# A change to a kernel

A Trainium2 kernel in raw Bass. Each change is traced through the code before it is run; then its result is given, and at the end why.

## The inputs

From the reference program:

~~~python
kernel_name = 'mk_pixart_resid_d2_seqx_r8_bb6ec2'
~~~

The reference program's inputs, by name, type and shape:

~~~text
x: float32 [32, 64, 128]
cond_1024: float32 [32, 128]
ctx_1024: float32 [32, 64, 128]
L0_xcond_W_attn: float32 [64, 256]
L0_xcond_b_attn: float32 [64]
L0_xcond_W_comb: float32 [128, 256]
L0_xcond_b_comb: float32 [128]
L0_xcond_W_ih: float32 [128, 128]
L0_xcond_b_ih: float32 [128]
L0_xcond_W_hh: float32 [128, 128]
L0_xcond_b_hh: float32 [128]
L0_xcond_W_out: float32 [128, 128]
L0_xcond_b_out: float32 [128]
L0_ffn_router_w: float32 [64, 128]
L0_ffn_e_bias: float32 [64]
L0_ffn_Wg: float32 [64, 128, 64]
L0_ffn_Wu: float32 [64, 128, 64]
L0_ffn_Wd: float32 [64, 64, 128]
L0_ffn_SWg: float32 [128, 128]
L0_ffn_SWu: float32 [128, 128]
L0_ffn_SWd: float32 [128, 128]
L1_xcond_attn1_wq: float32 [128, 1024]
L1_xcond_attn1_wk: float32 [128, 1024]
L1_xcond_attn1_wv: float32 [128, 1024]
L1_xcond_attn1_wo: float32 [1024, 128]
L1_xcond_attn1_bo: float32 [128]
L1_xcond_attn2_wq: float32 [128, 1024]
L1_xcond_attn2_wk: float32 [128, 1024]
L1_xcond_attn2_wv: float32 [128, 1024]
L1_xcond_attn2_wo: float32 [1024, 128]
L1_xcond_attn2_bo: float32 [128]
L1_xcond_ff_w1: float32 [128, 1024]
L1_xcond_ff_b1: float32 [1024]
L1_xcond_ff_w2: float32 [512, 128]
L1_xcond_ff_b2: float32 [128]
L1_xcond_norm1_w: float32 [128, 256]
L1_xcond_norm1_b: float32 [256]
L1_xcond_norm2_w: float32 [128, 256]
L1_xcond_norm2_b: float32 [256]
L1_xcond_norm3_w: float32 [128, 256]
L1_xcond_norm3_b: float32 [256]
L1_ffn_weight: float32 [128, 128]
L1_ffn_disha: float32 [64, 128]
~~~

## The kernel

This version passes the check below. Parts that the changes do not touch are left out, as marked.

~~~python
from contextlib import ExitStack
import concourse.bass as bass
from concourse import mybir
F32 = mybir.dt.float32
F16 = mybir.dt.float16
ALU = mybir.AluOpType
ACT = mybir.ActivationFunctionType
AX_X = mybir.AxisListType.X
P = 128
EPS = 1e-5
SPLIT = 4097.0
TAKEN = -3.0e38
IDLE_GAPS = 4
class Tally:
    def __init__(self, engine, sem, per):
        self.engine, self.sem, self.per = engine, sem, per
        self.base, self.n = 0, 0
    def round(self, k):
        assert self.n in (0, self.per), (self.n, self.per)
        self.base, self.n = k * self.per, 0
    def end(self):
        assert self.n == self.per, (self.n, self.per)
    def mark(self, ins):
        ins.then_inc(self.sem, 1)
        self.n += 1
    def settle(self, ins):
        self.mark(ins)
        self.engine.wait_ge(self.sem, self.base + self.n)
def build(nc, ins, out):
    B, T, D = ins["x"].shape
    L = ins["ctx_1024"].shape[1]
    E, _, I = ins["L0_ffn_Wg"].shape
    TL = P // B
    NT = T // TL
    CH = 4
    TPC = NT // CH
    SPC = T // CH
    CT = SPC * B
    PAIRS = E // 2
    NPAIR = B // 2
    G = 8
    GE = E // G
    TOPG = 4
    DH = 64
    H = ins["L1_xcond_attn1_wq"].shape[1] // DH
    HP = H // 2
# ... lines 47 to 49 left out
    with ctx:
        def sb(name, shape, dt=F32):
            return ctx.enter_context(nc.sbuf_tensor(name, shape, dt))
        def sem(name):
            return ctx.enter_context(nc.semaphore(name))
        ident = sb("ident", [P, P])
        ident16 = sb("ident16", [P, P], F16)
        ones_row = sb("ones_row", [1, P])
# ... lines 58 to 63 left out
        k_split, k_rsqrt, k_half, k_eps = (consts[:, i:i + 1] for i in range(4))
# ... lines 65 to 81 left out
        ctxT = sb("ctxT", [P, B * L])
        encC = sb("encC", [P, NPAIR, P])
        wg = sb("wg", [P, E, I])
        wu = sb("wu", [P, E, I])
        wd = sb("wd", [P, PAIRS, P])
# ... lines 87 to 94 stand in the diff
        b2_row = sb("b2_row", [1, P])
        norm_w = wo[0][:, 0:6, :].rearrange("p (n a) d -> p n (a d)", a=2)
        norm_b = sb("norm_b", [P, 6])
        ss = sb("ss", [P, 6, B])
        xtok = sb("xtok", [P, NT, P])
        xn = sb("xn", [P, NT, P])
        pick = xn[:, :, :].rearrange("p n d -> p (n d)").bitcast(F16).rearrange("p (n c) -> p n c", c=P)
# ... lines 102 to 107 stand in the diff
        (mean, var, den, rden, den_hi, den_lo) = (small[:, i, :] for i in range(6))
        ex = sb("ex", [P, 7, CT])
        raw_qk = wu[:, :, :].rearrange("p (a b) i -> p a (b i)", a=4)
# ... lines 111 to 114 left out
        rsum = sb("rsum", [B, 1])
# ... lines 116 to 128 left out
        stats = sb("stats", [P, TPC, 6])
        mv = sb("mv", [P, TPC, 2])
        rstd = sb("rstd", [P, TPC])
# ... lines 132 to 146 left out
        thcb = sb("thcb", [P, 2, 2, CT])
# ... lines 148 to 150 left out
        gu = ex[:, 3:5, :]
        hid = ex[:, 5:7, :]
        x2tok, a2tok = xn, cen
# ... lines 154 to 188 stand in the diff
        def bank(i):
            return ps[:, i, :]
        groups = []
# ... lines 192 to 210 left out
        N_RNN = len(groups)
# ... lines 212 to 216 left out
        for a in range(2):
            for g in range(4):
                heads = range(8 * (g // 2) + g % 2, 8 * (g // 2) + 8, 2)
# ... lines 220 to 226 stand in the diff
        N_SETUP = len(groups)
        def evacuated(eng, g):
            eng.wait_ge(s["setup_act"] if g % 2 else s["setup_dve"], g // 2 + 1)
        def width(items):
# ... lines 231 to 249 stand in the diff
            xv = ins["x"].rearrange("b (n t) d -> t b n d", t=TL)
            for tl in range(TL):
                sp.dma_start(xtok[tl * B:(tl + 1) * B, :, :], xv[tl]).then_inc(s["x_in"], 16)
            for a in range(2):
                sp.dma_start(ctx_tok[a * L:(a + 1) * L, :, :],
                             ins["ctx_1024"].rearrange("(j a) l d -> a l j d", a=2)[a]).then_inc(s["ctx_in"], 16)
# ... lines 256 to 261 stand in the diff
            evacuated(sp, N_SETUP - 1)
            evacuated(sp, N_SETUP - 2)
            sp.dma_start(wu[:, :, :], ins["L0_ffn_Wu"].rearrange("e h i -> h e i")).then_inc(s["moe_w_in"], 16)
            for a in range(2):
# ... lines 266 to 272 stand in the diff
                        sp.dma_start(wo[a][half * DH:(half + 1) * DH, t::2, :], view[half, t])\
                          .then_inc(s["att_w_in"], 16)
                sp.dma_start(bo_row[a][:, :], ins[f"L1_xcond_attn{a + 1}_bo"].unsqueeze(0)).then_inc(s["att_w_in"], 16)
            sp.dma_start(w1[:, :], ins["L1_xcond_ff_w1"]).then_inc(s["att_w_in"], 16)
            sp.dma_start(w2[:, :, :], ins["L1_xcond_ff_w2"].rearrange("(c p) n -> p c n", p=P)).then_inc(s["att_w_in"], 16)
            sp.dma_start(b1c[:, :], ins["L1_xcond_ff_b1"].rearrange("(c p) -> p c", p=P),
                         allow_slow_non_contiguous=True).then_inc(s["att_w_in"], 16)
            sp.dma_start(b2_row[:, :], ins["L1_xcond_ff_b2"].unsqueeze(0)).then_inc(s["att_w_in"], 16)
            outv = out.rearrange("b t d -> (b t) d").rearrange("(n p) d -> p n d", p=P)
            with sp.Fori(0, CH) as j:
# ... lines 283 to 289 stand in the diff
        @block.gpsimd
        def _(pool):
            chain = [0]
            def settle(ins_):
                chain[0] += 1
                ins_.then_inc(s["pool_chain"], 1)
                pool.wait_ge(s["pool_chain"], chain[0])
# ... lines 297 to 322 left out
            nc.gpsimd.memset(ones_row[:, :], 1.0).then_inc(s["consts_ready"], 2)
            pool.wait_ge(s["den0_ready"], 1)
            half_b = k_half.broadcast_to([P, NT])
            nc.gpsimd.tensor_tensor(den, var, half_b, ALU.pow).then_inc(s["den0_ready"], 1)
            def pool_chunk(k, c):
# ... lines 328 to 335 left out
                add, sub, mul = ALU.add, ALU.subtract, ALU.mult
# ... lines 337 to 344 left out
            pool.wait_ge(s["xn_ready"], 1)
# ... lines 346 to 350 left out
            pool.wait_ge(s["exact_ready"], CH * 17)
            pool.wait_ge(s["setup_ps"], N_RNN)
            settle(nc.gpsimd.memset(pick, 0.0))
            for half in range(2):
                view = pick[half * E:(half + 1) * E].rearrange("p n (a i) -> p n a i", a=2)
                nc.gpsimd.affine_select(out=view, in_=view, compare_op=ALU.not_equal, fill=1.0, base=0,
# ... lines 357 to 362 stand in the diff
                pool.wait_ge(s["stats_ready"], m + 1)
                t.settle(nc.gpsimd.tensor_tensor(rstd[:, :], mv[:, :, 1], k_eps.broadcast_to([P, TPC]), ALU.add))
                t.mark(nc.gpsimd.tensor_tensor(rstd[:, :], rstd[:, :], k_rsqrt.broadcast_to([P, TPC]), ALU.pow))
                for n in range(UNITS):
                    done = m * UNITS + n
                    pool.wait_ge(s["gu_ready"], done + 1)
                    if n < PAIRS:
                        pool.wait_ge(s["cb_ready"], m * PAIRS + n + 1)
                    if n >= 2:
                        pool.wait_ge(s["y_ready"], done - 1)
                    other = cbs[:, n % 2, :] if n < PAIRS else k_half.broadcast_to([P, CT])
                    nc.gpsimd.tensor_tensor(hid[:, n % 2, :], gu[:, n % 2, :], other, ALU.mult)\
                      .then_inc(s["hid_ready"], 1)
            stage(0)
# ... lines 377 to 396 stand in the diff
                for n in range(2):
                    pool.wait_ge(s["f_stats"], j * 2 + n + 1)
                    t.settle(nc.gpsimd.tensor_tensor(rstd[:, :], mv[:, :, 1], k_eps.broadcast_to([P, TPC]), ALU.add))
                    nc.gpsimd.tensor_tensor(rstd[:, :], rstd[:, :], k_rsqrt.broadcast_to([P, TPC]), ALU.pow)\
                      .then_inc(s["f_rstd"], 1)
        @block.scalar
        def _(act):
            for sbuf, name in ((raw_attn, "L0_xcond_W_attn"), (raw_comb, "L0_xcond_W_comb"), (raw_ih, "L0_xcond_W_ih"),
                               (raw_hh, "L0_xcond_W_hh"), (raw_out, "L0_xcond_W_out"), (raw_ffn, "L1_ffn_weight"),
                               (raw_cond, "cond_1024"), (raw_router, "L0_ffn_router_w")):
                act.dma_start(sbuf[:, :], ins[name]).then_inc(s["rnn_w_in"], 16)
            for t in range(2):
                act.dma_start(battn_row[:, t * L:(t + 1) * L], ins["L0_xcond_b_attn"].unsqueeze(0)).then_inc(s["rnn_w_in"], 16)
            act.dma_start(bout_row[:, :], ins["L0_xcond_b_out"].unsqueeze(0)).then_inc(s["rnn_w_in"], 16)
            act.dma_start(bcomb[:, :], ins["L0_xcond_b_comb"].unsqueeze(1)).then_inc(s["rnn_w_in"], 16)
            act.dma_start(b2col[:, 0:1], ins["L0_xcond_b_ih"].unsqueeze(1)).then_inc(s["rnn_w_in"], 16)
            act.dma_start(b2col[:, 1:2], ins["L0_xcond_b_hh"].unsqueeze(1)).then_inc(s["rnn_w_in"], 16)
            act.dma_start(ebias[:, :], ins["L0_ffn_e_bias"].partition_broadcast(P)).then_inc(s["rnn_w_in"], 16)
            for t in range(2):
                act.dma_start(dd[t * 64:(t + 1) * 64, :], ins["L1_ffn_disha"]).then_inc(s["norm_in"], 16)
            for n in range(3):
                act.dma_start(norm_w[:, n, :], ins[f"L1_xcond_norm{n + 1}_w"]).then_inc(s["norm_in"], 16)
            for n in range(3):
                act.dma_start(norm_b[:, 2 * n:2 * n + 2],
                              ins[f"L1_xcond_norm{n + 1}_b"].rearrange("(c p) -> p c", p=P),
                              allow_slow_non_contiguous=True).then_inc(s["norm_in"], 16)
            copy = nc.scalar.copy
# ... lines 424 to 430 stand in the diff
                                     accum_out=esum[:, :]).then_inc(s["exp_ready"], 1)
            def rnn_tanh(t, st):
                act.wait_ge(s["hn_ready"], t + 1)
                nc.scalar.activation(Hc[:, st, :], bank(7)[:, 64:64 + B], ACT.Tanh, bias=bh[:, :])\
                  .then_inc(s["h_ready"], 1)
            def xn_chunk(k):
                if not isinstance(k, int):
                    act.wait_ge(s["hn_ready"], k * SPC)
                nc.scalar.copy(xnc[:, :], xnT[:, bass.ds(k * CT, CT)]).then_inc(s["xnc_ready"], 1)
# ... lines 440 to 445 stand in the diff
                    act.wait_ge(s["router_ps"], m + 1)
                    nc.scalar.activation(ez[:, :, :], bank(0)[:, 0:TPC * E].rearrange("p (n e) -> p n e", e=E),
                                         ACT.Exp, scale=-1.0).then_inc(s["ez_ready"], 1)
                elif p == 6:
                    act.wait_ge(s["coefT_ps"], m + 1)
                    nc.scalar.copy(coefT[:, :], bank(4)[:, 0:256].bitcast(F16)).then_inc(s["coefT_ready"], 1)
            def unit(m, n):
                done = m * UNITS + n
                act.wait_ge(s["gu_ps"], done + 1)
                if n >= 2:
                    act.wait_ge(s["gu_ready"], done - 1)
                nc.scalar.activation(th[:, n % 2, :], bank(n % 2), ACT.Tanh, scale=0.5).then_inc(s["th_ready"], 1)
                if n < PAIRS:
                    act.wait_ge(s["cb_ps"], m * PAIRS + n + 1)
                    if n >= 2:
                        act.wait_ge(s["hid_ready"], done - 1)
                    nc.scalar.copy(cbs[:, n % 2, :], bank(4)).then_inc(s["cb_ready"], 1)
            def stage(k, m, recur):
                if recur:
                    xn_chunk(k)
                for gap in range(GAPS):
                    st, place = divmod(gap, IDLE_GAPS)
# ... lines 468 to 478 left out
            nc.scalar.copy(Hc[:, SPC - 1, :], condT).then_inc(s["h_ready"], 1)
            evacuated(act, N_RNN - 1)
            evacuated(act, N_RNN - 2)
            stage(0, None, True)
# ... lines 483 to 513 stand in the diff
                    nc.scalar.activation(th4[:, c, :], bank(4 + c), ACT.Gelu, bias=b1c[:, FC + c:FC + c + 1])\
                      .then_inc(s["f_gelu"], 1)
                act.wait_ge(s["f_nT2"], j + 1)
                nc.scalar.copy(xn2T[:, :], bank(5)).then_inc(s["f_n2"], 1)
        @block.vector
        def _(dve):
            V = nc.vector
            chain = [0]
            def settle(ins_):
                chain[0] += 1
                ins_.then_inc(s["dve_setup"], 1)
                dve.wait_ge(s["dve_setup"], chain[0])
            add, sub, mul = ALU.add, ALU.subtract, ALU.mult
# ... lines 527 to 550 left out
            V.tensor_scalar(small[:, 6, :], var, 1.0, None, mul).then_inc(s["den0_ready"], 1)
            dve.wait_ge(s["den0_ready"], 2)
# ... lines 553 to 574 left out
            settle(V.reciprocal(rden, den))
            V.tensor_tensor(xn[:, :, :], cen[:, :, :], rden.unsqueeze(2).broadcast_to([P, NT, P]), mul)\
# ... lines 577 to 584 stand in the diff
            settle(V.tensor_tensor(w_eff[:, :], w_T2[:, P:2 * P], dd[:, :], add))
            rt = Tally(dve, s["rnn_dve"], SPC)
            pt = Tally(dve, s["pro_dve"], 84)
            ut = Tally(dve, s["unit_dve"], UNITS)
            def rnn(t, place):
# ... lines 590 to 593 left out
                elif place == 1:
# ... lines 595 to 599 left out
                    V.tensor_tensor(eb[:, :], bank(7)[:, 0:B], ebmask[:, :], mul).then_inc(s["eb_ready"], 1)
# ... lines 601 to 604 left out
            def part(m, p):
                if p == 0:
                    dve.wait_ge(s["exact_ready"], (m + 1) * 17)
# ... lines 608 to 690 left out
            def unit(m, n):
                done = m * UNITS + n
                dve.wait_ge(s["th_ready"], done + 1)
                if n > 0:
                    dve.wait_ge(s["gu_ready"], done)
                ut.settle(V.scalar_tensor_tensor(ga[:, :], th[:, n % 2, :], 1.0, bank(n % 2), add, mul))
                if n >= 2:
                    dve.wait_ge(s["hid_ready"], done - 1)
                V.tensor_tensor(gu[:, n % 2, :], ga[:, :], bank(2 + n % 2), mul).then_inc(s["gu_ready"], 1)
            def stage(k, m, recur):
# ... lines 701 to 705 left out
                for gap in range(GAPS + 1):
                    st, place = divmod(gap, IDLE_GAPS)
# ... lines 708 to 714 left out
                if m is not None:
                    dve.wait_ge(s["gu_ready"], (m + 1) * UNITS)
                    dve.wait_ge(s["y_ready"], (m + 1) * UNITS)
                    dst = xT[:, :, bass.ds(m * SPC, SPC)].rearrange("p b t -> p t b")
                    dve.wait_ge(s["x1T_ready"], m + 1)
                    V.tensor_tensor(dst, dst, bank(5).rearrange("p (t b) -> p t b", b=B), add)\
                     .then_inc(s["x2_ready"], 1)
            stage(0, None, True)
            with dve.Fori(0, CH - 1) as m:
                stage(m + 1, m, True)
            stage(CH, CH - 1, False)
            evacuated(dve, n_norm)
# ... lines 727 to 781 stand in the diff
                a2 = a2tok[:, bass.ts(j, TPC), :]
                x2 = x2tok[:, bass.ts(j, TPC), :]
                def norm4(n, src):
                    for t in range(TPC):
                        ft.mark(V.bn_stats(stats[:, t, :], src[:, t, :]))
                    dve.wait_ge(s["f_dve"], ft.base + ft.n)
# ... lines 788 to 820 left out
        def _(pe):
            mm = nc.tensor.matmul
            need = {"rnn_w_in": 16 * 15, "ctx_in": 32, "xn_ready": 1, "qk_in": 64,
                    "norm_in": 16 * 8}
            def setup(g):
                what, items, dst, after = groups[g]
                if what != "none":
                    pe.wait_ge(s[what], need[what])
                if after is not None:
                    evacuated(pe, after)
                    evacuated(pe, after - 1)
                if g >= 8:
                    evacuated(pe, g - 8)
                for n, (col, item) in enumerate(items):
                    if item[0] == "t":
                        in_ = item[1]
                        k = in_.shape[0]
                        last = nc.tensor.transpose(bank(g % 8)[:, col:col + k], in_, ident[0:k, 0:k])
                    else:
                        last = mm(bank(g % 8)[:, col:col + item[2].shape[-1]], item[1], item[2], start=True, stop=True)
                last.then_inc(s["setup_ps"], 1)
# ... lines 842 to 903 left out
            def unit(m, n):
                done = m * UNITS + n
# ... lines 906 to 914 left out
                mm(bank(2 + n % 2), b, xn2T[:, :], start=True, stop=True).then_inc(s["gu_ps"], 1)
# ... lines 916 to 927 left out
            def stage(k, m, recur):
                kk[0] = k
                for gap in range(GAPS + 2):
                    st, place = divmod(gap, IDLE_GAPS)
# ... lines 932 to 940 left out
                if m is not None:
                    pe.wait_ge(s["x2_ready"], m + 1)
            stage(0, None, True)
            with pe.Fori(0, CH - 1) as m:
# ... lines 945 to 998 stand in the diff
                    last = nc.tensor.transpose(bank(0)[:, t * P:(t + 1) * P], xn2c[:, t, :], ident[:, :])
                last.then_inc(s["f_nT"], 1)
# ... lines 1001 to 1035 left out
~~~

## The check

Each version is built for the chip and then run in the instruction-level simulator with its race detector on. The run must end, and the outputs must be finite and agree with the reference within bounds. A version can fail by a data race, a semaphore race, a deadlock, NaN or inf, wrong values, a read of memory that it has not written, or a refusal by the build. The simulator fills memory that was never written with NaN and refuses most reads of bytes that still belong to an earlier tile.

## Change 1, to the kernel above

~~~diff
--- before.py
+++ after.py
@@ -87,8 +87,8 @@
         swg = sb("swg", [P, P])
         swu = sb("swu", [P, P])
         swd = sb("swd", [P, P])
-        M = [sb(f"M{a}", [P, H, P]) for a in range(2)]
-        wv = [sb(f"wv{a}", [P, H * DH]) for a in range(2)]
+        M = [sb(f"M{a}", [P, 2, H, P], F16) for a in range(2)]
+        wv = sb("wv", [P, 2, 2, H * DH], F16)
         wo = [sb(f"wo{a}", [P, HP, P]) for a in range(2)]
         bo_row = [sb(f"bo_row{a}", [1, P]) for a in range(2)]
         b1c = sb("b1c", [P, 2 * FC])
@@ -102,6 +102,7 @@
         cen = sb("cen", [P, NT, P])
         xnT = sb("xnT", [P, NT * P])
         xT = sb("xT", [P, B, T])
+        wv32 = xT[:, :, :].rearrange("p (a b) t -> p a (b t)", a=2)
         Hc = sb("Hc", [P, SPC, B])
         xnc = sb("xnc", [P, CT])
         small = sb("small", [P, 24, NT])
@@ -154,35 +155,42 @@
         wg_f, wu_f, wd_f = (w[:, :, :].rearrange("p a b -> p (a b)") for w in (wg, wu, wd))
         th4 = wd_f[:, 0:FC * CT].rearrange("p (c n) -> p c n", n=CT)
         hid4 = wd_f[:, FC * CT:].rearrange("p (c n) -> p c n", n=CT)
-        x2s = sb("x2s", [P, P])
-        ctxs = sb("ctxs", [P, P])
-        xin = sb("xin", [P, P])
-        r1 = sb("r1", [P, P])
-        nrm = sb("nrm", [P, P])
-        hT = sb("hT", [P, P])
-        ast = sb("ast", [P, 6])
-        amv = sb("amv", [P, 2])
-        arstd = sb("arstd", [P, 1])
-        Gs = wg_f[:, 0:2048].rearrange("p (b h q) -> p b h q", b=2, q=64)
-        Vbd = wg_f[:, 2048:4096].rearrange("p (b h d) -> p b h d", b=2, d=P)
-        Pm, Pn = (wu_f[:, i * 1024:(i + 1) * 1024].rearrange("p (b h k) -> p b h k", b=2, k=64) for i in range(2))
-        amax = sb("amax", [P, 2, HP])
-        asum = sb("asum", [P, 2, HP])
-        PT = wu_f[:, 2048:3072].rearrange("p (b r d) -> p b r d", b=2, d=P)
-        OT = wu_f[:, 3072:4096].rearrange("p (h b q) -> p h b q", b=2, q=64)
+        def stream(x, gv, pp, po):
+            g16 = gv[:, 0:2048].bitcast(F16).rearrange("p (x b h q) -> p x b h q", x=2, b=2, q=64)
+            t = {"G": g16, "V": gv[:, 2048:4096].rearrange("p (b h d) -> p b h d", b=2, d=P),
+                 "Pm": pp[:, 0:1024].rearrange("p (b h k) -> p b h k", b=2, k=64),
+                 "Pn": pp[:, 1024:2048].rearrange("p (b h k) -> p b h k", b=2, k=64),
+                 "PT": po[:, 0:1024].rearrange("p (b r d) -> p b r d", b=2, d=P),
+                 "OT": po[:, 1024:2048].rearrange("p (h b q) -> p h b q", b=2, q=64)}
+            few = thcb[:, 0 if x == "A" else 1, :, :].rearrange("p a b -> p (a b)")
+            for n, name in enumerate(("x2s", "ctx32", "xin", "r1", "nrm", "h32", "h", "c")):
+                t[name] = few[:, n * P:(n + 1) * P]
+            for name in ("h", "c"):
+                t[name] = t[name].bitcast(F16).rearrange("p (x d) -> p x d", x=2)
+            for name, n in (("st", 6), ("mv", 2), ("rstd", 1)):
+                t[name] = sb(f"{x}_{name}_sb", [P, n])
+            for name in ("amax", "asum"):
+                t[name] = sb(f"{x}_{name}_sb", [P, 2, HP])
+            t["small"] = 0 if x == "A" else 1
+            return t
+        enc_f = encC[:, :, :].rearrange("p j d -> p (j d)")
+        streams = {"A": stream("A", wg_f, wd_f[:, 0:2048], wd_f[:, 2048:4096]),
+                   "B": stream("B", wu_f, xnT, enc_f)}
         ps = ctx.enter_context(nc.psum_tensor("ps", [P, 8, 512], F32))
         s = {n: sem(n) for n in (
             "consts_ready", "waited_apart", "pick_ready", "x_in", "rnn_w_in", "ctx_in", "moe_w_in", "att_w_in", "qk_in", "norm_in", "out_stored",
-            "setup_ps", "setup_dve", "setup_act", "dve_setup", "den0_ready", "den_ready", "xn_ready", "pool_chain", "exact_ready",
+            "setup_ps", "setup_dve", "setup_act", "split_hi", "dve_setup", "den0_ready", "den_ready", "xn_ready", "pool_chain", "exact_ready",
             "xnc_ready", "logits_ready", "nmax_ready", "exp_ready", "diag_ready", "eT_ready", "eb_ready",
             "comb_ps_ready", "comb_ready", "hn_ready", "h_ready", "rnn_dve",
             "wout_ps", "flags_ready", "cnt_ready", "stats_ready", "rstd_ready", "norm_ready", "tr_ready",
             "x1T_ready", "xn2T_ready", "router_ps", "ez_ready", "coef_ready", "coefT_ps", "coefT_ready",
             "pro_dve", "gu_ps", "cb_ps", "th_ready", "cb_ready", "gu_ready", "hid_ready", "y_ready", "x2_ready",
             "unit_dve",
-            "a_slices", "a_x2T", "a_xin", "a_stats", "a_rstd", "a_norm", "a_nT", "a_hT", "a_Gps", "a_Gdve", "a_Gact",
-            "a_Vps", "a_V", "a_Sps", "a_sub", "a_exp", "a_rsum", "a_P", "a_PTps", "a_PT", "a_Ops", "a_O",
-            "a_Wps", "a_dve", "a_pool", "vbd_zero",
+            "vbd_zero", "wv_in", "wv_split",
+            *(f"{x}_{y}" for x in "AB" for y in (
+                "slices", "ctx_split", "x2_ps", "stats", "rstd", "norm", "nT_ps", "h32", "h_hi", "h_lo", "G_ps", "G_hi", "G_lo",
+                "V_ps", "V_sb", "S_ps", "sub", "exp", "rsum", "P_ready", "PT_ps", "PT_sb", "O_ps", "O_dve", "O_act",
+                "W_ps", "done", "dve", "pool")),
             "f_stats", "f_rstd", "f_norm", "f_nT", "f_hT", "f_up", "f_gelu", "f_hid", "f_down", "f_nT2", "f_n2", "f_last", "f_dve", "f_pool", "f_out")}
         def apart(eng):
             eng.sem_inc(s["waited_apart"], 1)
@@ -220,7 +228,7 @@
                 groups.append(("none", [((h % 8 // 2) * P, ("m", big[64 * (h % 2):64 * (h % 2) + 64, 2 * a, h // 2, :],
                                                        big[64 * (h % 2):64 * (h % 2) + 64, 2 * a + 1, h // 2, :]))
                                         for h in heads],
-                               M[a][:, heads[0]:heads[-1] + 1:2, :], N_RNN + 8 - 1))
+                               (M[a], heads[0]), N_RNN + 8 - 1))
         n_norm = len(groups)
         groups.append(("norm_in", [(j * B, ("m", norm_w[:, j // 2, (j % 2) * P:(j % 2 + 1) * P], condT))
                                    for j in range(6)], ss[:, :, :].rearrange("p a b -> p (a b)"), 2))
@@ -231,19 +239,37 @@
             last, what = items[-1]
             n = what[1].shape[0] if what[0] == "t" else what[2].shape[-1]
             return last + n
-        def evac(eng, copy, g, post=None):
+        def splits(g):
+            return isinstance(groups[g][2], tuple)
+        def evac_split(dve, g):
+            m, h0 = groups[g][2]
+            hi, lo = (m[:, x, h0:h0 + 7:2, :] for x in range(2))
+            src = bank(g % 8).rearrange("p (a b) -> p a b", b=P)
+            dve.wait_ge(s["setup_ps"], g + 1)
+            nc.vector.tensor_copy(hi, src).then_inc(s["split_hi"], 1)
+            dve.wait_ge(s["split_hi"], g - N_RNN - 7)
+            nc.vector.tensor_tensor(lo, src, hi, ALU.subtract)\
+              .then_inc(s["setup_act"] if g % 2 else s["setup_dve"], 1)
+        def evac(eng, copy, g):
             need, items, dst, _ = groups[g]
             eng.wait_ge(s["setup_ps"], g + 1)
-            src = bank(g % 8)[:, 0:width(items)]
-            if len(dst.shape) == 3:
-                src = src.rearrange("p (a b) -> p a b", b=P)
-            copy(dst, src).then_inc(s["setup_act"] if g % 2 else s["setup_dve"], 1)
+            copy(dst, bank(g % 8)[:, 0:width(items)]).then_inc(s["setup_act"] if g % 2 else s["setup_dve"], 1)
         GAPS = IDLE_GAPS * SPC
         PRO = {0: 0, 1: 1, 3: 2, 5: 3, 7: 4, 9: 5, 12: 6}
         UNITS = PAIRS + 1
         U0, U1 = 13, 60
         unit_gap = [U0 + (n * (U1 - U0)) // (UNITS - 1) for n in range(UNITS)]
         units_at = {g: [n for n in range(UNITS) if unit_gap[n] == g] for g in range(GAPS + 4)}
+        ROUNDS = NPAIR // 2
+        def turns(eng, half):
+            def body(i, before):
+                for a in range(2):
+                    half(("A", i, a), ("B", i, 0) if a else before)
+                    half(("B", i, a), ("A", i, a))
+            body(0, None)
+            with eng.Fori(0, ROUNDS - 1) as j:
+                body(j + 1, ("B", j, 1))
+            half(None, ("B", ROUNDS - 1, 1))
         block = ctx.enter_context(nc.Block())
         @block.sync
         def _(sp):
@@ -256,6 +282,8 @@
             for a in range(2):
                 for j, w in enumerate(("wq", "wk")):
                     sp.dma_start(raw_qk[:, 2 * a + j, :], ins[f"L1_xcond_attn{a + 1}_{w}"]).then_inc(s["qk_in"], 16)
+            for a in range(2):
+                sp.dma_start(wv32[:, a, :], ins[f"L1_xcond_attn{a + 1}_wv"]).then_inc(s["wv_in"], 16)
             sp.dma_start(wg[:, :, :], ins["L0_ffn_Wg"].rearrange("e h i -> h e i")).then_inc(s["moe_w_in"], 16)
             for sbuf, name in ((swg, "L0_ffn_SWg"), (swu, "L0_ffn_SWu"), (swd, "L0_ffn_SWd")):
                 sp.dma_start(sbuf[:, :], ins[name]).then_inc(s["moe_w_in"], 16)
@@ -266,7 +294,6 @@
                 sp.dma_start(wd[a * I:(a + 1) * I, :, :],
                              ins["L0_ffn_Wd"].rearrange("(n a) i h -> a i n h", a=2)[a]).then_inc(s["moe_w_in"], 16)
             for a in range(2):
-                sp.dma_start(wv[a][:, :], ins[f"L1_xcond_attn{a + 1}_wv"]).then_inc(s["att_w_in"], 16)
                 for half in range(2):
                     view = ins[f"L1_xcond_attn{a + 1}_wo"].rearrange("(r A s d) n -> A s d r n", A=2, s=2, d=DH)
                     for t in range(2):
@@ -283,7 +310,7 @@
                 sp.wait_ge(s["f_out"], j + 1)
                 sp.dma_start(outv[:, bass.ts(j, TPC), :], x2tok[:, bass.ts(j, TPC), :]).then_inc(s["out_stored"], 16)
             sp.wait_ge(s["out_stored"], 16 * CH)
-        ATT_DMAS = 2 * (1 + 4 + 1) + 4
+        ATT_DMAS = 2 * (4 + 1) + 4
         RNN_DMAS = 16
         MOE_DMAS = 7
         NORM_DMAS = 6
@@ -357,6 +384,10 @@
                                         pattern=[[-2, PAIRS], [-1, 2], [0, I]], channel_multiplier=1)\
                   .then_inc(s["pick_ready"], 1)
             pool.wait_ge(s["pick_ready"], 2)
+            pool.wait_ge(s["wv_in"], 32)
+            settle(nc.gpsimd.tensor_copy(wv[:, :, 0, :], wv32))
+            nc.gpsimd.tensor_tensor(wv[:, :, 1, :], wv32, wv[:, :, 0, :], ALU.subtract).then_inc(s["wv_split"], 1)
+            pool.wait_ge(s["wv_split"], 1)
             def stage(m):
                 t = Tally(pool, s["rstd_ready"], 2)
                 t.round(m)
@@ -377,20 +408,32 @@
             with pool.Fori(0, CH - 1) as m:
                 stage(m + 1)
             pool.wait_ge(s["y_ready"], CH * UNITS)
-            nc.gpsimd.memset(Vbd[:, :, :, :], 0.0).then_inc(s["vbd_zero"], 1)
-            with pool.Fori(0, NPAIR) as i:
-                t = Tally(pool, s["a_pool"], 3)
-                t.round(i)
-                for n in range(3):
-                    pool.wait_ge(s["a_stats"], i * 3 + n + 1)
-                    t.settle(nc.gpsimd.tensor_tensor(arstd[:, :], amv[:, 1:2], k_eps, ALU.add))
-                    nc.gpsimd.tensor_tensor(arstd[:, :], arstd[:, :], k_rsqrt, ALU.pow).then_inc(s["a_rstd"], 1)
-                    if n > 0:
-                        for b in range(2):
-                            pool.wait_ge(s["a_rsum"], i * 4 + (n - 1) * 2 + b + 1)
-                            nc.gpsimd.tensor_tensor(Pn[:, b, :, :], Pm[:, b, :, :],
-                                                    asum[:, b, :].unsqueeze(2).broadcast_to([P, HP, 64]), ALU.mult)\
-                              .then_inc(s["a_P"], 1)
+            for x in "AB":
+                nc.gpsimd.memset(streams[x]["V"], 0.0).then_inc(s["vbd_zero"], 1)
+            pool.wait_ge(s["vbd_zero"], 2)
+            def half(first, last):
+                if first is None:
+                    return
+                x, i, a = first
+                t, q = streams[x], 2 * i + a
+                tally = tallies[x]
+                if a == 0:
+                    tally.round(i)
+                    pool.wait_ge(s[f"{x}_slices"], 2 * i + 2)
+                    nc.gpsimd.tensor_tensor(t["c"][:, 1, :], t["ctx32"][:, :], t["c"][:, 0, :], ALU.subtract)\
+                      .then_inc(s[f"{x}_ctx_split"], 1)
+                for n in ((0, 1) if a == 0 else (2,)):
+                    pool.wait_ge(s[f"{x}_stats"], 3 * i + n + 1)
+                    tally.settle(nc.gpsimd.tensor_tensor(t["rstd"][:, :], t["mv"][:, 1:2], k_eps, ALU.add))
+                    nc.gpsimd.tensor_tensor(t["rstd"][:, :], t["rstd"][:, :], k_rsqrt, ALU.pow)\
+                      .then_inc(s[f"{x}_rstd"], 1)
+                for b in range(2):
+                    pool.wait_ge(s[f"{x}_rsum"], 2 * q + b + 1)
+                    nc.gpsimd.tensor_tensor(t["Pn"][:, b], t["Pm"][:, b],
+                                            t["asum"][:, b, :].unsqueeze(2).broadcast_to([P, HP, 64]), ALU.mult)\
+                      .then_inc(s[f"{x}_P_ready"], 1)
+            tallies = {x: Tally(pool, s[f"{x}_pool"], 3) for x in "AB"}
+            turns(pool, half)
             with pool.Fori(0, CH) as j:
                 t = Tally(pool, s["f_pool"], 2)
                 t.round(j)
@@ -424,7 +467,8 @@
             def setup(g):
                 evac(act, copy, g)
             for g in range(1, N_SETUP, 2):
-                setup(g)
+                if not splits(g):
+                    setup(g)
             def rnn_exp(t):
                 act.wait_ge(s["nmax_ready"], t + 1)
                 nc.scalar.activation(e_sb[:, :], bank(6)[0:B, 0:2 * L], ACT.Exp, bias=nmax[:, :],
@@ -440,6 +484,7 @@
             def part(m, p):
                 if p == 3:
                     act.wait_ge(s["tr_ready"], 2 * m + 1)
+                    act.wait_ge(s["wv_split"], 1)
                     nc.scalar.copy(xT[:, :, bass.ds(m * SPC, SPC)].rearrange("p b t -> p t b"),
                                    bank(1).rearrange("p (t b) -> p t b", b=B)).then_inc(s["x1T_ready"], 1)
                 elif p == 4:
@@ -483,31 +528,48 @@
             with act.Fori(0, CH - 1) as m:
                 stage(m + 1, m, True)
             stage(CH, CH - 1, False)
-            with act.Fori(0, NPAIR) as i:
-                act.wait_ge(s["x2_ready"], CH)
-                nc.scalar.copy(x2s[:, :], xT[:, :, :].rearrange("p b t -> p (b t)")[:, bass.ts(i, P)]).then_inc(s["a_slices"], 1)
-                nc.scalar.copy(ctxs[:, :], ctxT[:, bass.ts(i, P)]).then_inc(s["a_slices"], 1)
-                act.wait_ge(s["vbd_zero"], 1)
-                for a in range(2):
-                    q = i * 2 + a
-                    for g in (1, 3):
-                        act.wait_ge(s["a_Gps"], q * 4 + g + 1)
-                        nc.scalar.copy(Gs[:, :, 4 * g:4 * g + 4, :].rearrange("p b h q -> p h b q"),
-                                       bank(2 + g).rearrange("p (h b q) -> p h b q", h=4, b=2)).then_inc(s["a_Gact"], 1)
-                    act.wait_ge(s["a_Vps"], q + 1)
+            act.wait_ge(s["x2_ready"], CH)
+            act.wait_ge(s["vbd_zero"], 2)
+            xT_f = xT[:, :, :].rearrange("p b t -> p (b t)")
+            def half(first, last):
+                if first is not None:
+                    x, i, a = first
+                    t, q = streams[x], 2 * i + a
+                    pair = i * 2 + (x == "B")
+                    if a == 0:
+                        nc.scalar.copy(t["x2s"][:, :], xT_f[:, bass.ts(pair, P)]).then_inc(s[f"{x}_slices"], 1)
+                        nc.scalar.copy(t["ctx32"][:, :], ctxT[:, bass.ts(pair, P)])
+                        nc.scalar.copy(t["c"][:, 0, :], ctxT[:, bass.ts(pair, P)]).then_inc(s[f"{x}_slices"], 1)
+                    act.wait_ge(s[f"{x}_h32"], 2 * q + 2)
+                    nc.scalar.copy(t["h"][:, 0, :], t["h32"][:, :]).then_inc(s[f"{x}_h_hi"], 1)
+                    for g in range(4):
+                        act.wait_ge(s[f"{x}_G_ps"], 4 * q + g + 1)
+                        nc.scalar.copy(t["G"][:, 0, :, 4 * g:4 * g + 4, :].rearrange("p b h q -> p h b q"),
+                                       bank(2 + g).rearrange("p (h b q) -> p h b q", h=4, b=2)).then_inc(s[f"{x}_G_hi"], 1)
+                if last is not None:
+                    y, i2, a2 = last
+                    u, r = streams[y], 2 * i2 + a2
+                    for b in range(2):
+                        act.wait_ge(s[f"{y}_PT_ps"], 2 * r + b + 1)
+                        nc.scalar.copy(u["PT"][:, b], bank(6 + b).rearrange("p (r x) -> p r x", x=P))\
+                          .then_inc(s[f"{y}_PT_sb"], 1)
+                if first is not None:
+                    act.wait_ge(s[f"{x}_V_ps"], q + 1)
                     for b in range(2):
                         for A in range(2):
-                            src = ps[64 * b:64 * b + 64, 6:8, :].rearrange("p k (r a x) -> p (k r) a x", a=2, x=2 * DH)
+                            src = ps[64 * b:64 * b + 64, 2:4, :].rearrange("p k (r a x) -> p (k r) a x", a=2, x=2 * DH)
                             nc.scalar.copy(
-                                Vbd[64 * A:64 * A + 64, b, :, 64 * A:64 * A + 64].rearrange("p (r t) x -> p r t x", t=2),
-                                src[:, :, A, :].rearrange("p r (t x) -> p r t x", t=2)).then_inc(s["a_V"], 1)
+                                t["V"][64 * A:64 * A + 64, b, :, 64 * A:64 * A + 64].rearrange("p (r t) x -> p r t x", t=2),
+                                src[:, :, A, :].rearrange("p r (t x) -> p r t x", t=2)).then_inc(s[f"{x}_V_sb"], 1)
+                if last is not None:
+                    act.wait_ge(s[f"{y}_O_ps"], 2 * r + 2)
+                    nc.scalar.copy(u["OT"][:, :, 1, :], bank(7).rearrange("p (h x) -> p h x", x=64)).then_inc(s[f"{y}_O_act"], 1)
+                if first is not None:
                     for b in range(2):
-                        act.wait_ge(s["a_sub"], q * 2 + b + 1)
-                        nc.scalar.activation(Pm[:, b, :, :], Pm[:, b, :, :], ACT.Exp, scale=1.0 / DH ** 0.5)\
-                          .then_inc(s["a_exp"], 1)
-                    for b in range(2):
-                        act.wait_ge(s["a_PTps"], q * 2 + b + 1)
-                        nc.scalar.copy(PT[:, b, :, :], bank(4 + b).rearrange("p (r x) -> p r x", x=P)).then_inc(s["a_PT"], 1)
+                        act.wait_ge(s[f"{x}_sub"], 2 * q + b + 1)
+                        nc.scalar.activation(t["Pm"][:, b], t["Pm"][:, b], ACT.Exp, scale=1.0 / DH ** 0.5)\
+                          .then_inc(s[f"{x}_exp"], 1)
+            turns(act, half)
             with act.Fori(0, CH) as j:
                 for c in range(FC):
                     act.wait_ge(s["f_up"], j * 2 * FC + 2 * c + 2)
@@ -577,8 +639,11 @@
              .then_inc(s["xn_ready"], 1)
             def setup(g):
                 evac(dve, V.tensor_copy, g)
-            for g in range(0, N_SETUP, 2):
-                setup(g)
+            for g in range(N_SETUP):
+                if splits(g):
+                    evac_split(dve, g)
+                elif g % 2 == 0:
+                    setup(g)
             settle(V.tensor_tensor(bh[:, :], b2col[:, 0:1], b2col[:, 1:2], add))
             dve.wait_ge(s["norm_in"], 16 * 8)
             evacuated(dve, 2)
@@ -727,55 +792,70 @@
             for j in range(6):
                 last = V.tensor_scalar(ss[:, j, :], ss[:, j, :], norm_b[:, j:j + 1], 1.0 if j % 2 == 0 else 0.0, add, add)
                 settle(last)
-            at = Tally(dve, s["a_dve"], 15)
-            with dve.Fori(0, NPAIR) as i:
-                at.round(i)
-                dve.wait_ge(s["a_x2T"], i + 1)
-                x2ps = bank(0)[:, 0:P]
-                x2 = x2tok[:, bass.ds(i, 1), :].rearrange("p n d -> p (n d)")
-                at.settle(V.tensor_copy(x2, x2ps))
-                def stats_of(x, n):
-                    at.settle(V.bn_stats(ast[:, :], x))
-                    apart(dve)
-                    V.bn_aggr(amv[:, :], ast[:, :]).then_inc(s["a_stats"], 1)
-                    dve.wait_ge(s["a_rstd"], i * 3 + n + 1)
-                stats_of(x2ps, 0)
-                at.settle(V.tensor_scalar(xin[:, :], x2ps, amv[:, 0:1], arstd[:, :], sub, mul))
-                a2 = a2tok[:, bass.ds(i, 1), :].rearrange("p n d -> p (n d)")
-                for a, (res, new) in enumerate(((xin[:, :], r1[:, :]), (r1[:, :], a2))):
-                    q = i * 2 + a
-                    stats_of(res, a + 1)
-                    V.tensor_scalar(nrm[:, :], res, amv[:, 0:1], arstd[:, :], sub, mul).then_inc(s["a_norm"], 1)
-                    dve.wait_ge(s["a_nT"], q + 1)
+            tallies = {x: Tally(dve, s[f"{x}_dve"], 14) for x in "AB"}
+            def half(first, last):
+                if first is not None:
+                    x, i, a = first
+                    t, q = streams[x], 2 * i + a
+                    pair = i * 2 + (x == "B")
+                    small = bank(t["small"])
+                    tally = tallies[x]
+                    def stats_of(v, n):
+                        tally.settle(V.bn_stats(t["st"][:, :], v))
+                        apart(dve)
+                        V.bn_aggr(t["mv"][:, :], t["st"][:, :]).then_inc(s[f"{x}_stats"], 1)
+                        dve.wait_ge(s[f"{x}_rstd"], 3 * i + n + 1)
+                    if a == 0:
+                        tally.round(i)
+                        dve.wait_ge(s[f"{x}_x2_ps"], i + 1)
+                        x2ps = small[:, 128:256]
+                        tally.settle(V.tensor_copy(x2tok[:, bass.ds(pair, 1), :].rearrange("p n d -> p (n d)"), x2ps))
+                        stats_of(x2ps, 0)
+                        tally.settle(V.tensor_scalar(t["xin"][:, :], x2ps, t["mv"][:, 0:1], t["rstd"][:, :], sub, mul))
+                    res = t["xin"] if a == 0 else t["r1"]
+                    stats_of(res[:, :], a + 1)
+                    V.tensor_scalar(t["nrm"][:, :], res[:, :], t["mv"][:, 0:1], t["rstd"][:, :], sub, mul)\
+                     .then_inc(s[f"{x}_norm"], 1)
+                    dve.wait_ge(s[f"{x}_nT_ps"], q + 1)
                     for b in range(2):
-                        V.tensor_scalar(hT[:, b * 64:(b + 1) * 64], bank(1)[:, b * 64:(b + 1) * 64],
-                                        ss[:, 2 * a, bass.ds(i * 2 + b, 1)], ss[:, 2 * a + 1, bass.ds(i * 2 + b, 1)],
-                                        mul, add).then_inc(s["a_hT"], 1)
-                    for g in (0, 2):
-                        dve.wait_ge(s["a_Gps"], q * 4 + g + 1)
-                        V.tensor_copy(Gs[:, :, 4 * g:4 * g + 4, :].rearrange("p b h q -> p h b q"),
-                                      bank(2 + g).rearrange("p (h b q) -> p h b q", h=4, b=2)).then_inc(s["a_Gdve"], 1)
+                        V.tensor_scalar(t["h32"][:, b * 64:(b + 1) * 64], small[:, b * 64:(b + 1) * 64],
+                                        ss[:, 2 * a, bass.ds(pair * 2 + b, 1)], ss[:, 2 * a + 1, bass.ds(pair * 2 + b, 1)],
+                                        mul, add).then_inc(s[f"{x}_h32"], 1)
+                    dve.wait_ge(s[f"{x}_h_hi"], q + 1)
+                    V.tensor_tensor(t["h"][:, 1, :], t["h32"][:, :], t["h"][:, 0, :], sub).then_inc(s[f"{x}_h_lo"], 1)
+                    for g in range(4):
+                        dve.wait_ge(s[f"{x}_G_hi"], 4 * q + g + 1)
+                        lo, hi = (t["G"][:, n, :, 4 * g:4 * g + 4, :].rearrange("p b h q -> p h b q") for n in (1, 0))
+                        V.tensor_tensor(lo, bank(2 + g).rearrange("p (h b q) -> p h b q", h=4, b=2), hi, sub)\
+                         .then_inc(s[f"{x}_G_lo"], 1)
+                if last is not None:
+                    y, i2, a2 = last
+                    u, r = streams[y], 2 * i2 + a2
+                    dve.wait_ge(s[f"{y}_O_ps"], 2 * r + 1)
+                    V.tensor_copy(u["OT"][:, :, 0, :], bank(6).rearrange("p (h x) -> p h x", x=64)).then_inc(s[f"{y}_O_dve"], 1)
+                if first is not None:
                     for b in range(2):
-                        dve.wait_ge(s["a_Sps"], q * 2 + b + 1)
-                        S = bank(2 + b).rearrange("p (h k) -> p h k", k=64)
-                        at.settle(V.tensor_reduce(amax[:, b, :], S, AX_X, ALU.max))
-                        V.tensor_tensor(Pm[:, b, :, :], S, amax[:, b, :].unsqueeze(2).broadcast_to([P, HP, 64]), sub)\
-                         .then_inc(s["a_sub"], 1)
+                        dve.wait_ge(s[f"{x}_S_ps"], 2 * q + b + 1)
+                        S = bank(4 + b).rearrange("p (h k) -> p h k", k=64)
+                        tally.settle(V.tensor_reduce(t["amax"][:, b, :], S, AX_X, ALU.max))
+                        V.tensor_tensor(t["Pm"][:, b], S, t["amax"][:, b, :].unsqueeze(2).broadcast_to([P, HP, 64]), sub)\
+                         .then_inc(s[f"{x}_sub"], 1)
                     for b in range(2):
-                        dve.wait_ge(s["a_exp"], q * 2 + b + 1)
-                        at.settle(V.tensor_reduce(asum[:, b, :], Pm[:, b, :, :], AX_X, add))
-                        V.reciprocal(asum[:, b, :], asum[:, b, :]).then_inc(s["a_rsum"], 1)
-                    for b in range(2):
-                        dve.wait_ge(s["a_Ops"], q * 2 + b + 1)
-                        V.tensor_copy(OT[:, :, b, :], bank(6 + b).rearrange("p (h x) -> p h x", x=64)).then_inc(s["a_O"], 1)
-                    dve.wait_ge(s["a_Wps"], q + 1)
-                    last = V.tensor_tensor(new, bank(1)[:, 128:256], res, add)
-                    if a == 0:
-                        at.settle(last)
+                        dve.wait_ge(s[f"{x}_exp"], 2 * q + b + 1)
+                        tally.settle(V.tensor_reduce(t["asum"][:, b, :], t["Pm"][:, b], AX_X, add))
+                        V.reciprocal(t["asum"][:, b, :], t["asum"][:, b, :]).then_inc(s[f"{x}_rsum"], 1)
+                if last is not None:
+                    dve.wait_ge(s[f"{y}_W_ps"], r + 1)
+                    w = bank(u["small"])[:, 256:384]
+                    if a2 == 0:
+                        tallies[y].settle(V.tensor_tensor(u["r1"][:, :], w, u["xin"][:, :], add))
                     else:
-                        at.mark(last)
-                dve.wait_ge(s["a_dve"], at.base + at.n)
-                at.end()
+                        pair2 = i2 * 2 + (y == "B")
+                        V.tensor_tensor(a2tok[:, bass.ds(pair2, 1), :].rearrange("p n d -> p (n d)"), w, u["r1"][:, :], add)\
+                         .then_inc(s[f"{y}_done"], 1)
+            turns(dve, half)
+            for x in "AB":
+                dve.wait_ge(s[f"{x}_done"], ROUNDS)
             ft = Tally(dve, s["f_dve"], 18)
             with dve.Fori(0, CH) as j:
                 ft.round(j)
@@ -945,54 +1025,81 @@
                 stage(m + 1, m, True)
             stage(CH, CH - 1, False)
             pe.wait_ge(s["att_w_in"], 16 * ATT_DMAS)
-            with pe.Fori(0, NPAIR) as i:
-                pe.wait_ge(s["a_slices"], i * 2 + 2)
-                nc.tensor.transpose(bank(0)[:, 0:P], x2s[:, :], ident[:, :]).then_inc(s["a_x2T"], 1)
-                for a in range(2):
-                    q = i * 2 + a
-                    src = hT if a == 0 else ctxs
-                    pe.wait_ge(s["a_norm"], q + 1)
-                    nc.tensor.transpose(bank(1)[:, 0:P], nrm[:, :], ident[:, :]).then_inc(s["a_nT"], 1)
-                    pe.wait_ge(s["a_hT"], q * 2 + 2)
+            pe.wait_ge(s["wv_split"], 1)
+            HALVES = ((0, 0), (0, 1), (1, 0))
+            def half(first, last):
+                if first is not None:
+                    x, i, a = first
+                    t, q = streams[x], 2 * i + a
+                    small = bank(t["small"])
+                    if a == 0:
+                        pe.wait_ge(s[f"{x}_slices"], 2 * i + 1)
+                        if not isinstance(i, int):
+                            pe.wait_ge(s[f"{x}_done"], i)
+                        nc.tensor.transpose(small[:, 128:256], t["x2s"][:, :], ident[:, :]).then_inc(s[f"{x}_x2_ps"], 1)
+                    pe.wait_ge(s[f"{x}_norm"], q + 1)
+                    nc.tensor.transpose(small[:, 0:128], t["nrm"][:, :], ident[:, :]).then_inc(s[f"{x}_nT_ps"], 1)
+                    src = t["h"] if a == 0 else t["c"]
+                    if a == 1:
+                        pe.wait_ge(s[f"{x}_ctx_split"], i + 1)
+                    o = {"A": "B", "B": "A"}[x]
+                    if last is not None:
+                        _, i2, a2 = last
+                        pe.wait_ge(s[f"{o}_V_sb"], 4 * (2 * i2 + a2) + 4)
+                        pe.wait_ge(s[f"{o}_sub"], 2 * (2 * i2 + a2) + 2)
+                    pe.wait_ge(s[f"{x}_h_lo"], q + 1)
                     for g in range(4):
                         for h in range(4):
-                            last = mm(bank(2 + g)[:, h * P:(h + 1) * P], M[a][:, 4 * g + h, :], hT[:, :],
-                                      start=True, stop=True)
-                        last.then_inc(s["a_Gps"], 1)
+                            for n, (u, v) in enumerate(HALVES):
+                                m = mm(bank(2 + g)[:, h * P:(h + 1) * P], M[a][:, u, 4 * g + h, :], t["h"][:, v, :],
+                                       start=(n == 0), stop=(n == 2))
+                        m.then_inc(s[f"{x}_G_ps"], 1)
+                if last is not None:
+                    y, i2, a2 = last
+                    u_, r = streams[y], 2 * i2 + a2
+                    for b in range(2):
+                        pe.wait_ge(s[f"{y}_P_ready"], 2 * r + b + 1)
+                        for k in range(HP // 2):
+                            m = nc.tensor.transpose(bank(6 + b)[:, k * P:(k + 1) * P],
+                                                    u_["Pn"][:, b, 2 * k:2 * k + 2, :].rearrange("p h k -> p (h k)"),
+                                                    ident[:, :])
+                        m.then_inc(s[f"{y}_PT_ps"], 1)
+                if first is not None:
+                    pe.wait_ge(s[f"{x}_G_lo"], 4 * q + 2)
                     for v in range(2):
-                        last = mm(bank(6 + v), src[:, :], wv[a][:, v * 512:(v + 1) * 512], start=True, stop=True)
-                    last.then_inc(s["a_Vps"], 1)
-                    pe.wait_ge(s["a_Gdve"], q * 2 + 2)
-                    pe.wait_ge(s["a_Gact"], q * 2 + 2)
+                        for n, (u, w) in enumerate(HALVES):
+                            m = mm(bank(2 + v), src[:, u, :], wv[:, a, w, v * 512:(v + 1) * 512],
+                                   start=(n == 0), stop=(n == 2))
+                    m.then_inc(s[f"{x}_V_ps"], 1)
+                if last is not None:
+                    pe.wait_ge(s[f"{y}_V_sb"], 4 * r + 4)
+                    for b in range(2):
+                        pe.wait_ge(s[f"{y}_PT_sb"], 2 * r + b + 1)
+                        for k in range(HP // 2):
+                            for n in range(2):
+                                h = 2 * k + n
+                                m = mm(bank(6 + b)[:, h * 64:(h + 1) * 64], u_["V"][:, b, h, :],
+                                       u_["PT"][:, b, k, n * 64:(n + 1) * 64], start=True, stop=True)
+                        m.then_inc(s[f"{y}_O_ps"], 1)
+                if first is not None:
+                    pe.wait_ge(s[f"{x}_G_lo"], 4 * q + 4)
                     for b in range(2):
                         for h in range(HP):
-                            last = mm(bank(2 + b)[:, h * 64:(h + 1) * 64],
-                                      Gs[:, b, 2 * h:2 * h + 2, :].rearrange("p h q -> p (h q)"),
-                                      src[:, b * 64:(b + 1) * 64], start=True, stop=True)
-                        last.then_inc(s["a_Sps"], 1)
-                    for b in range(2):
-                        pe.wait_ge(s["a_P"], q * 2 + b + 1)
-                        for r in range(HP // 2):
-                            last = nc.tensor.transpose(bank(4 + b)[:, r * P:(r + 1) * P],
-                                                       Pn[:, b, 2 * r:2 * r + 2, :].rearrange("p h k -> p (h k)"),
-                                                       ident[:, :])
-                        last.then_inc(s["a_PTps"], 1)
-                    pe.wait_ge(s["a_V"], q * 4 + 4)
-                    for b in range(2):
-                        pe.wait_ge(s["a_PT"], q * 2 + b + 1)
-                        for r in range(HP // 2):
-                            for t in range(2):
-                                h = 2 * r + t
-                                last = mm(bank(6 + b)[:, h * 64:(h + 1) * 64], Vbd[:, b, h, :],
-                                          PT[:, b, r, t * 64:(t + 1) * 64], start=True, stop=True)
-                        last.then_inc(s["a_Ops"], 1)
-                    pe.wait_ge(s["a_O"], q * 2 + 2)
-                    w = bank(1)[:, 128:256]
-                    mm(w, ones_row[:, :], bo_row[a][:, :], start=True, stop=False)
+                            for n, (u, v) in enumerate(HALVES):
+                                m = mm(bank(4 + b)[:, h * 64:(h + 1) * 64],
+                                       t["G"][:, u, b, 2 * h:2 * h + 2, :].rearrange("p h q -> p (h q)"),
+                                       src[:, v, b * 64:(b + 1) * 64], start=(n == 0), stop=(n == 2))
+                        m.then_inc(s[f"{x}_S_ps"], 1)
+                if last is not None:
+                    pe.wait_ge(s[f"{y}_O_dve"], r + 1)
+                    pe.wait_ge(s[f"{y}_O_act"], r + 1)
+                    w = bank(u_["small"])[:, 256:384]
+                    mm(w, ones_row[:, :], bo_row[a2][:, :], start=True, stop=False)
                     for h in range(HP):
-                        last = mm(w, OT[:, h, :, :].rearrange("p b q -> p (b q)"), wo[a][:, h, :],
-                                  start=False, stop=(h == HP - 1))
-                    last.then_inc(s["a_Wps"], 1)
+                        m = mm(w, u_["OT"][:, h, :, :].rearrange("p b q -> p (b q)"), wo[a2][:, h, :],
+                               start=False, stop=(h == HP - 1))
+                    m.then_inc(s[f"{y}_W_ps"], 1)
+            turns(pe, half)
             with pe.Fori(0, CH) as j:
                 pe.wait_ge(s["f_norm"], j * 2 * TPC + TPC)
                 for t in range(TPC):
~~~

### Trace

1. Hunks in order.
 - `M` becomes F16 `[P, 2, H, P]`, and `wv` becomes one F16 tensor.
 - `wv32` views `xT`.
 - The attention scratch is replaced by `stream(...)` views over `wg`, `wu`, `wd`, `xnT`, `encC` and `thcb`.
 - New semaphores: `split_hi`, `wv_in`, `wv_split`, and 29 names for each of A and B.
 - The M groups' `dst` is a tuple, handled by `evac_split`; `evac` loses its 3-D branch.
 - `turns` orders half-steps.
 - sp gains the `wv32` DMAs, and `ATT_DMAS` drops.
 - Pool gains the wv split and a new attention loop. Act, DVE and PE get new attention loops in banks 0 to 7.

2. Shapes. Stream B takes `enc_f[:, 0:2048]` and slices are P columns of `(b t)`. These fit B=32, T=64, NPAIR=16, CT=512, H=16, HP=8. `wv32` is [128, 2, 1024]. `few` holds 8 x 128 = 1024 floats, exactly one `thcb[:, n]`. G holds 2048 floats, or 4096 halves = 2·2·16·64. V holds 2·8·128 = 2048. All of these fit.

3. Space and semaphores. Each M stays at 8192 bytes per partition, and wv stays at 8192 in total. Six 512-byte tiles go and only small statistics tiles arrive, so SBUF shrinks. The semaphores number 11+10+7+6+7+7+9+1+3+58+15 = 134, under the 256 on the core that the Trainium skill gives in its overview, of which some are reserved.

4. Could `setup_act`, now raised by two engines, meet a wait early? The first split group is N_RNN+8, and its matmuls carry `after` = N_RNN+7. PE therefore waits for `evacuated` of N_RNN+7 and N_RNN+6, so every Act increment up to there precedes any DVE one. If `n_norm` is odd, Act and DVE may add in either order at the end. The remaining waits there are sp's, DVE's and PE's on the last groups, which need totals, and PE's on N_RNN+8, which precedes Act's `n_norm` copy. No wait can be met wrongly.

5. `evac_split` waits `split_hi >= g - N_RNN - 7`, which is 1 for g=N_RNN+8 and 8 for the last. Head slices `h0:h0+7:2` give 0,2,4,6 up to 9,11,13,15. The subtraction has one PSUM input and one SBUF input with an SBUF output, so it is legal on DVE.

6. `evac` no longer reshapes a 3-D `dst`. The groups in the left-out lines 192 to 216 may have such a `dst`; this is not visible. The printed `ss` destination is 2-D.

7. Does `wv32` in `xT` collide? The DMAs wait on nothing. Pool waits `wv_in` 32, copies, settles, subtracts and raises `wv_split`. Act's first write of `xT` at part 3 waits `wv_split`. DVE's add follows `x1T_ready`. Whether a left-out alias places an early buffer in `xT` is not shown. Pool reaches this point after `pick_ready`, which the units of m=0 need anyway, so no printed line makes a cycle.

8. DMA count: per `a`, 4 `wo` and 1 `bo_row`, so 10; plus `w1`, `w2`, `b1c` and `b2_row` gives 14. `2 * (4 + 1) + 4` is 14.

9. Tallies on DVE. With a=0: copy, bn_stats, xin, bn_stats, 2 amax and 2 asum, so 8. `r1` in the next half makes 9. With a=1: bn_stats, 2 amax and 2 asum, so 5. The total is 14. Pool settles 2 + 1 = 3. In `turns`, body(0) leaves both at full. The looped body starts A at base 14(j+1) and B one half later. B's `r1` falls in half (A,i,1), before B's next round. The final half uses only `done`.

10. Order of one half, x first and y last.
 - PE: nT(x), G(x), PT(y), V(x), O(y), S(x), W(y).
 - Act: h_hi, G_hi, PT, V, OT, exp.
 - DVE: stats, h, G_lo, O, sub, rsum, W add.

 Could these wait in a ring? G_lo needs only G_hi. PT needs P_ready(y), from Pool's previous half. Act's V copy follows PE's V, which needs `G_lo >= 4q+2`. O needs PT_sb, which Act does before V. S follows O, DVE copies O before it waits for S, and Act copies OT before exp. W waits both O copies. Each wait points to something earlier in this interleaving.

11. Banks 2 to 5. G(x) overwrites y's V in banks 2 and 3 and y's S in 4 and 5. PE waits `V_sb >= 4r+4` and `sub >= 2r+2` for the other stream, which is y. For x=(A,i,1), y=(B,i,0) these are 8i+4 and 4i+2: Act raises V_sb 4 per half and DVE raises sub 2. V(x) waits G_lo of g=0,1, and S(x) waits 4q+4. Act reads G before DVE through `G_hi`, so neither collides with the other.

12. Banks 6 and 7. O overwrites PT after PT_sb of the same b. The next PT follows W in PE order, and W waited O_dve and O_act. For the O copies, Act reads bank 7 and DVE bank 6.

13. Banks 0 and 1. Could the round's x2 transpose race with the W read of the previous round? For i=j+1 PE waits `done >= j+1`. DVE raises A's `done` for round j in half (B,j,1), and B's in half (A,j+1,0), just before each is needed. For a=1 the nT write follows `norm`, which follows the settled `r1`.

14. SBUF reuse.
 - h is rewritten by Act after `h32` of the next q, which DVE reaches after the earlier S_ps.
 - G, V and PT are rewritten after a later PE increment. The Trainium skill states in the TensorE page that matmuls complete in program order.
 - Pn(x) is rewritten after rsum of the next q. DVE gets there only after O_ps, and O follows PE's transposes of the old Pn.
 - c[1] is written by Pool after `slices >= 2i+2`. PE reads it for a=1 after `ctx_split >= i+1`.

15. `ctx32` carries no increment of its own. Pool reads it after the increment on the following c[0] copy. Both are Act instructions, and the Trainium skill's PSUM page calls that queue strict FIFO, which concerns the queue. That page attaches increments to the completion of the carrying instruction and does not say separately that an earlier Act write is complete too. c[0] comes after ctx32 on the same pipeline and has the same size, so out-of-order landing is unlikely, but some doubt remains.

16. First writes over old data. Act writes `thcb` after `x2_ready` CH, which follows the units' th, cbs and hid reads. Pool zeroes both V views after `y_ready`, and Act waits `vbd_zero` 2. The f stage writes `th4` and `hid4` in `wd_f` after DVE has waited both `done` at 8, when A's Pm, Pn, PT and OT are dead.

17. PE's G, V and S accumulations open with n==0 and close with n==2 per column block, with no other group open in that bank, so the `has_written` clearing harms nothing. Three of the four half products leave an error near 2^-22, plus fp16 subnormal rounding near 3e-8 absolute. That is too small to move a softmax over 64 keys visibly. G_lo's operands have three free dims, within the 3-D patterns of tensor_tensor.

18. Weighing. No printed line gives a fault. The doubts are the unseen aliases of `xT`, unseen 3-D setup destinations, and the unsignalled `ctx32` copy. The riskiest new access is G(x) over the other stream's V and S banks, closed by the `V_sb` and `sub` waits. The forecast is a pass.

Verdict before the run: it passes the check (chance of passing: 70 in 100).

### Result

The version passed the check.

## Why change 1 passed

A near version failed with a data race:

~~~text
PsumBankConflict: PSUM bank conflict (core 0): DVE READ(ps) and the earlier PE WRITE(ps) both use PSUM bank 0, partitions 0-31, and nothing orders them: the earlier instruction is PE instruction #2744 and engine DVE is only synchronized with PE instructions through #2743.
Prior Instruction I-6417 :  PE Matmult wait:S[A_slices]>=R[PE_tmp_6414] out=[dt.float32@ps_set+128:[[4096, 128], [1, 128]]] in=[dt.float32@ident_set:[[128, 128], [1, 128]], dt.float32@thcb_set:[[2048, 128], [1, 128]]] start_tensor_calc=True stop_tensor_calc=True is_transpose=True tile_size=(128, 128) tile_position=(0, 0)  update:S[A_x2_ps]++1
[cut]
~~~

From that version to this one:

~~~diff
--- before.py
+++ after.py
@@ -187,9 +187,9 @@
             "pro_dve", "gu_ps", "cb_ps", "th_ready", "cb_ready", "gu_ready", "hid_ready", "y_ready", "x2_ready",
             "unit_dve",
-            "att_done", "vbd_zero", "wv_in", "wv_split",
+            "vbd_zero", "wv_in", "wv_split",
             *(f"{x}_{y}" for x in "AB" for y in (
                 "slices", "ctx_split", "x2_ps", "stats", "rstd", "norm", "nT_ps", "h32", "h_hi", "h_lo", "G_ps", "G_hi", "G_lo",
                 "V_ps", "V_sb", "S_ps", "sub", "exp", "rsum", "P_ready", "PT_ps", "PT_sb", "O_ps", "O_dve", "O_act",
-                "W_ps", "dve", "pool")),
+                "W_ps", "done", "dve", "pool")),
             "f_stats", "f_rstd", "f_norm", "f_nT", "f_hT", "f_up", "f_gelu", "f_hid", "f_down", "f_nT2", "f_n2", "f_last", "f_dve", "f_pool", "f_out")}
         def apart(eng):
@@ -853,7 +853,8 @@
                         pair2 = i2 * 2 + (y == "B")
                         V.tensor_tensor(a2tok[:, bass.ds(pair2, 1), :].rearrange("p n d -> p (n d)"), w, u["r1"][:, :], add)\
-                         .then_inc(s["att_done"], 1)
+                         .then_inc(s[f"{y}_done"], 1)
             turns(dve, half)
-            dve.wait_ge(s["att_done"], NPAIR)
+            for x in "AB":
+                dve.wait_ge(s[f"{x}_done"], ROUNDS)
             ft = Tally(dve, s["f_dve"], 18)
             with dve.Fori(0, CH) as j:
@@ -1034,4 +1035,6 @@
                     if a == 0:
                         pe.wait_ge(s[f"{x}_slices"], 2 * i + 1)
+                        if not isinstance(i, int):
+                            pe.wait_ge(s[f"{x}_done"], i)
                         nc.tensor.transpose(small[:, 128:256], t["x2s"][:, :], ident[:, :]).then_inc(s[f"{x}_x2_ps"], 1)
                     pe.wait_ge(s[f"{x}_norm"], q + 1)
~~~

The place most likely to break is the small bank that each stream reuses across rounds: bank 0 for A, bank 1 for B. In half ("B", j, 1) PE puts A's W in `bank(u_["small"])[:, 256:384]`, and DVE reads it there for the final add. PE's next half is ("A", j+1, 0), which transposes into `small[:, 128:256]`. The columns differ but the bank is the same.

The near version lacked a completion wait there. The message shows a PE transpose into `ps` at +128, waiting only on `A_slices`, against a DVE read of bank 0. DVE is synchronized only through PE #2743, while the transpose is #2744. The read is likely A's last add, although the message does not print that instruction.

The passing version counts that add as `A_done`, and PE executes `pe.wait_ge(s[f"{x}_done"], i)` first. At i = 1 it needs 1, which A's add of round 0 supplies. B gets its count in half ("A", j+1, 0), before its own transpose. Round 0 has no earlier add. The rule comes from the message, and the PSUM page agrees: two engines must be ordered per bank × quadrant, even at disjoint columns. The shared `att_done` gave PE no such edge.

The trace in hindsight. The forecast was right. Step 13 decided it: it found the x2 transpose against the previous round's W read and closed it with `done >= j+1`. Step 3 is false in "The semaphores number 134": the fourth row of names holds 5, not 6, so the total is 133, still under the 256 on the core, of which some are reserved. Steps 6 and 7 rested on left-out lines; the simulator run settles their doubts about 3-D destinations and `xT` aliases for this build. The race detector accepted the `ctx32` copy of step 15, but that settles nothing about the chip.

To carry over. When per-stream PSUM scratch is carried across loop rounds, check that the first PE write of a round waits for the other engine's last read of that same bank, even at disjoint columns.
